# A change to a kernel

A Trainium2 kernel in raw Bass. Each change is traced through the code before it is run; then its result is given, and at the end why.

## The inputs

From the reference program:

~~~python
kernel_name = 'mk_adaln_d1_jaxref_r8_f7d8bc'
~~~

The reference program's inputs, by name, type and shape:

~~~text
L0_attn_x: float32 [16, 512, 128]
L0_attn_Win: float32 [128, 256]
L0_attn_bin_: float32 [256]
L0_attn_Bp: float32 [256, 16]
L0_attn_Cp: float32 [16, 256]
L0_attn_Dp: float32 [256]
L0_attn_Wout: float32 [256, 128]
L0_attn_bout: float32 [128]
L0_ffn_Wr: float32 [128, 8]
L0_ffn_br: float32 [8]
L0_ffn_W1: float32 [8, 128, 512]
L0_ffn_b1: float32 [8, 512]
L0_ffn_g1: float32 [8, 512]
L0_ffn_be1: float32 [8, 512]
L0_ffn_W2: float32 [8, 512, 128]
L0_ffn_b2: float32 [8, 128]
L0_ffn_g2: float32 [8, 128]
L0_ffn_be2: float32 [8, 128]
L0_c: float32 [16, 128]
L0_wmod: float32 [128, 768]
~~~

## The kernel

This version passes the check below. Parts that the changes do not touch are left out, as marked.

~~~python
from contextlib import ExitStack
import concourse.bass as bass
from concourse import mybir
def adaln_ssm_moe_kernel(nc, x_in, win_in, bin_in, bp_in, cp_in, dp_in, wout_in, bout_in, wr_in, br_in,
                         w1_in, b1_in, g1_in, be1_in, w2_in, b2_in, g2_in, be2_in, c_in, wmod_in, out):
    F32, F32R, BF16 = mybir.dt.float32, mybir.dt.float32r, mybir.dt.bfloat16
    I32, U32 = mybir.dt.int32, mybir.dt.uint32
    ALU = mybir.AluOpType
    ACT = mybir.ActivationFunctionType
    AX = mybir.AxisListType.X
    B, L, D = x_in.shape
    P = 128
    J = L // P
    T = B * L
    NT = T // P
    DI, NS = bp_in.shape
    CI = DI // P
    E, _, F = w1_in.shape
    CF = F // P
    TOPK = 2
    EPS = 1e-5
    DECAY = 0.9
    REGION = T + P
    EXPERT_TILES = TOPK * NT + E - 1
    SPARE = E * REGION
    NSPARE = EXPERT_TILES - TOPK * NT
    ROW = D + 2
    NOWHERE = 65536.0
    ROUND1_BATCHES = 4
    GROUP_ENDS = (ROUND1_BATCHES, 7, 10, 13, 14, 15, 16)
    ROUND1 = (ROUND1_BATCHES * J * TOPK * P - E * (P - 1)) // P
    ROUND2 = EXPERT_TILES - ROUND1
    assert ROUND1 % 8 == 0 and GROUP_ENDS[-1] == B and max(ROUND1, ROUND2) <= P
    assert D == P and B % 8 == 0 and E * CF == 4 * J * TOPK
    x_v = x_in.rearrange("b l d -> (b l) d").rearrange("(n p) d -> p n d", p=P)
    out_v = out.rearrange("b l d -> (b l) d").rearrange("(n p) d -> p n d", p=P)
    rows_d = nc.dram_tensor("expert_rows", (SPARE + NSPARE * P, ROW), F32, kind="Internal").ap()
    results_d = nc.dram_tensor("expert_results", (TOPK * T, D), F32, kind="Internal").ap()
    results_v = results_d.rearrange("(n p k) d -> p n (k d)", p=P, k=TOPK)
    sums_d = nc.dram_tensor("column_sums", (2, E, D), F32, kind="Internal").ap()
    shifts_d = nc.dram_tensor("expert_shifts", (E, 3 * D), F32, kind="Internal").ap()
    gates_d = nc.dram_tensor("gate_b_rows", (1, B * D), F32, kind="Internal").ap()
    with ExitStack() as ctx:
# ... lines 44 to 52 left out
        SLOTS = 8
        shifts = sb("shifts", [P, SLOTS, 3 * D])
        shifts_flat = shifts[:].rearrange("p n d -> p (n d)")
        gb_rows = sb("gb_rows", [P, B, D])
# ... lines 57 to 72 left out
        RESULTS = 8
# ... lines 74 to 78 left out
        mod = sb("mod", [P, 5, B])
# ... lines 80 to 89 left out
        means = gb_rows
# ... lines 91 to 98 left out
        before = sb("before", [P, P], BF16)
# ... lines 100 to 108 left out
        padding = sb("padding", [P, ROW])
# ... lines 110 to 117 left out
        assert L == F
# ... lines 119 to 130 left out
        RING = 5
        rows_ring = sb("rows_ring", [P, RING, J, ROW])
        rows = [rows_ring[:, k, :, :] for k in range(RING)]
# ... lines 134 to 136 left out
        hot = [sb(f"hot_{q}", [P, J, TOPK, E]) for q in range(2)]
        hots = [sb(f"hots_{q}", [P, J + 1, E], BF16) for q in range(2)]
        region = sb("region", [P, E], BF16)
        placed = [sb(f"placed_{q}", [P, J, TOPK, E]) for q in range(2)]
        slot = [sb(f"slot_{k}", [P, J, TOPK], I32) for k in range(RING)]
        GROUPS = len(GROUP_ENDS)
        EE = GROUPS * E
        cnt = sb("cnt", [P, EE])
        cnt_i = sb("cnt_i", [P, GROUPS, E], I32)
# ... lines 146 to 164 left out
        experts = sb("experts", [P, EXPERT_TILES], I32)
        tile_row = sb("tile_row", [P, EXPERT_TILES], I32)
        hrow = [sb(f"hrow_{n}", [P, ROW])[:] for n in range(SLOTS)]
# ... lines 168 to 173 left out
        sde = [sb(f"sde_{q}", [P, 2]) for q in range(2)]
        rse = [sb(f"rse_{q}", [P, 2]) for q in range(2)]
# ... lines 176 to 179 left out
        VS = 8
        vs = [wmod[:, (2 + n) * D:(3 + n) * D] for n in range(4)] + [sb(f"vs_{n}", [P, D])[:] for n in range(4, VS)]
        second_gains = [t[0:E, :] for t in vs[VS - 2:]]
        TARGETS = 32
        target = [sb(f"target_{n}", [P, 1], I32) for n in range(TARGETS)]
        gate = sb("gate", [P, TOPK, NT])
        COUNTS = slice(2 * J * E, 2 * J * E + E)
        y0g = n1
        ysum = n2
# ... lines 189 to 194 stand in the diff
        def tiles_for(b):
            return GROUP_ENDS[[b < end for end in GROUP_ENDS].index(True)] * J * TOPK + E - 1
        def piece_tile(b, j):
            return FIRST_COMBINED + 2 * (b * J + j)
        def pieces_at(i):
            return [(b, j) for b in range(EARLY) for j in range(J) if piece_tile(b, j) == i]
        assert all(tiles_for(b) + 11 <= piece_tile(b, 0) for b in range(EARLY))
        WIDE_UNTIL = 32
        xi_flat = [t[:].rearrange("p c l -> p (c l)") for t in xi]
        y += [xi_flat[0][:, n * D:(n + 1) * D] for n in range(RESULTS)]
        mix_flat = mixT_both[:].rearrange("p q l -> p (q l)")
        shift_rows = [shifts[:, n, :] for n in range(SLOTS)]
        shift_rows += [of[:, n * 3 * D:(n + 1) * 3 * D] for of in (xi_flat[1], mix_flat) for n in range(2)]
        shift_rows += [scan[0][:, 0:3 * D], scan[1][:, 0:3 * D], spare_gb[0][:, 0:3 * D], spare_gb[1][:, 0:3 * D].bitcast(F32)]
        def ring(i):
            return i % (2 * SLOTS) if i < WIDE_UNTIL else i % SLOTS
        def pair(i):
            return ring(i) // 2
        def pair_uses(i):
            return sum(pair(m) == pair(i) for m in range(min(i // 2 * 2 + 2, EXPERT_TILES)))
        def shift_lane(i):
            return ring(i) // 2 if i < WIDE_UNTIL else ring(i)
        def shift_uses(i):
            until = i // 2 * 2 + 2 if i < WIDE_UNTIL else i + 1
            return sum(shift_lane(m) == shift_lane(i) for m in range(until))
        def last_user(i):
            return max((m for m in range(i) if ring(m) == ring(i)), default=None)
# ... lines 222 to 225 left out
        late01 = {11: early01[1],
                  12: idle_rows[:, 0:J * TOPK * D].rearrange("p (j k) -> p j k", j=J),
                  13: idle_rows[:, J * TOPK * D:2 * J * TOPK * D].rearrange("p (j k) -> p j k", j=J),
                  14: mixT_both[:].rearrange("p q l -> p (q l)").rearrange("p (j k) -> p j k", j=J),
                  15: W2[:].rearrange("p e d -> p (e d)")[:, 0:J * TOPK * D].rearrange("p (j k) -> p j k", j=J)}
        late_gb = {11: second_gb[0], 12: second_gb[1], 13: early_gb[1], 14: second_gb[0], 15: early_gb[0]}
        late_total = {b: bank[b % 4][:].rearrange("p (j d) -> p j d", j=J) for b in range(EARLY, LAST)}
        assert EARLY == 11 and LAST == 15 and GROUP_ENDS[-2] == LAST
# ... lines 234 to 241 left out
        shifts_loaded = [sem(f"shifts_loaded{n}") for n in range(SLOTS)]
# ... lines 243 to 247 left out
        gb_stored, gb_loaded, b1_stored = sem("gb_stored"), sem("gb_loaded"), sem("b1_stored")
# ... lines 249 to 262 left out
        rows_stored = [sem(f"rows_stored{k}") for k in range(RING)]
        sums_done, sums_copied, sums_stored, sums_loaded, w2_ready = (
            sem("sums_done"), sem("sums_copied"), sem("sums_stored"), sem("sums_loaded"), sem("w2_ready"))
        count_done, counts_ready, table_step, spread_ready, spread_done, table_ready, padding_stored = (
            sem("count_done"), sem("counts_ready"), sem("table_step"), sem("spread_ready"), sem("spread_done"),
            sem("table_ready"), sem("padding_stored"))
        hrow_loaded = [sem(f"hrow_loaded{n}") for n in range(SLOTS)]
        (t3_done, h3hi_ready, h3lo_ready, h_done, r_ready, tr_done, rT_ready, y_done, stf_ready, v0_ready, v_ready, sty_ready,
         vg_ready, vs_ready, y_ready, target_ready) = [sem(n) for n in (
             "t3_done", "h3hi_ready", "h3lo_ready", "h_done", "r_ready", "tr_done", "rT_ready", "y_done", "stf_ready", "v0_ready",
             "v_ready", "sty_ready", "vg_ready", "vs_ready", "y_ready", "target_ready")]
        mve_ready, sde_ready, rse_ready = sem("mve_ready"), sem("sde_ready"), sem("rse_ready")
        results_stored = [sem(f"pair_of_results_stored{n}") for n in range(RESULTS)]
# ... lines 276 to 280 left out
        lead_ready, half_gate_ready, gates_ready, last_y_ready = sem("lead_ready"), sem("half_gate_ready"), sem("gates_ready"), sem("last_y_ready")
# ... lines 282 to 285 left out
        PER = 16 * J * TOPK
        def on(i, n):
            return not isinstance(i, int) or 0 <= i < n
        FIRST1, LAST1 = -2, B + 2
        SUMS_FROM, W2_FROM, W2_PIECES = 2, 12, 5
        W2_STEPS = -(-E * CF // W2_PIECES)
        TABLE1_FROM, TABLE1_WRITTEN = ROUND1_BATCHES + 4, ROUND1_BATCHES + 4
        TABLE2_STEPS = 13
        assert TABLE2_STEPS % 2 == 1 and TABLE2_STEPS + SLOTS <= ROUND1
        assert SUMS_FROM + E + 2 <= W2_FROM and W2_FROM + W2_STEPS <= LAST1 + 1
        TURN = 8
        FIRST2, LAST2 = -1, EXPERT_TILES + 4
        assert E == B // 2
        def stored(b, k):
            return -(-(b - k) // RING) * PER
        def norms(s):
            return slice(0 if on(s - 1, EXPERT_TILES) else 1, 2 if on(s - 4, EXPERT_TILES) else 1)
        def run(step, first):
            for s in range(first, LAST1 + 1):
                step(s, s % 2, s // 2, s % RING)
# ... lines 306 to 310 left out
        def tiles(b):
            return bass.ds(b * J, J)
        @block.sync
        def _(sp):
# ... lines 315 to 326 left out
            sp.dma_start(br[:], br_in.rearrange("(o e) -> o e", o=1).broadcast_to([P, E])).then_inc(small_loaded, 16)
# ... lines 328 to 350 left out
            sp.dma_start(gates_d.rearrange("o (b d) -> (o b) d", b=B), gb_raw[:]).then_inc(gb_stored, 16)
            sp.wait_ge(sums_copied, 2)
            sp.dma_start(sums_d, w2_sums).then_inc(sums_stored, 16)
            sp.dma_start(shifts_d[:, 0:D].rearrange("(o e) d -> o e d", o=1), w2_sums[0:1, :, :]).then_inc(shifts_stored, 16)
            sp.wait_ge(sums_stored, 16)
            sp.wait_ge(shifts_stored, 16)
            sp.dma_start(means[:, 0:E, :], sums_d[1:2].broadcast_to([P, E, D])).then_inc(sums_loaded, 16)
# ... lines 358 to 362 left out
            sp.wait_ge(dve_setup, SETUP_PADDING)
            for n in range(NSPARE):
                sp.dma_start(rows_d[SPARE + n * P:SPARE + (n + 1) * P, :], padding[:]).then_inc(spare_stored, 16)
            for n, src in ((0, g2_in), (1, be2_in)):
                sp.dma_start(second_gains[n], src).then_inc(second_gains_loaded, 16)
            sp.wait_ge(second_gains_loaded, 32)
            for n in range(2):
                sp.dma_start(shifts_d[:, (1 + n) * D:(2 + n) * D], second_gains[n]).then_inc(shifts_stored, 16)
# ... lines 371 to 408 stand in the diff
            for k in range(RING):
                sp.wait_ge(rows_stored[k], stored(B, k))
            def results_of(tiles_stored):
                for n in range(RESULTS):
                    last = max(i for i in range(tiles_stored) if pair(i) == n)
                    sp.wait_ge(results_stored[n], 16 * pair_uses(last))
            def load_early(b):
                if b == 0 or tiles_for(b) > tiles_for(b - 1):
                    results_of(tiles_for(b))
                if b >= 2:
                    sp.wait_ge(early_sum_ready, (b - 1) * J)
                sp.dma_start(early01[b % 2], results_v[:, tiles(b), :]).then_inc(early_loaded[b % 2], 16)
# ... lines 421 to 430 stand in the diff
                    store_early(STORED_AT[i])
            for b in range(EARLY - 2):
                if piece_tile(b, 0) + 23 >= EXPERT_TILES:
                    store_early(b)
            def load_late(b):
                results_of(tiles_for(b))
                sp.dma_start(late01[b], results_v[:, tiles(b), :]).then_inc(late_loaded[b], 16)
            sp.wait_ge(early_sum_ready, (EARLY - 1) * J)
# ... lines 439 to 453 left out
            def store_last(h):
                sp.wait_ge(last_out_ready, h + 1)
                half = slice(LAST * J + h * HALF, LAST * J + (h + 1) * HALF)
# ... lines 457 to 464 left out
        def _(pool):
            nc.gpsimd.iota(offs[:], pattern=[[1, P]], base=0, channel_multiplier=-1).then_inc(pool_consts, 1)
            nc.gpsimd.iota(iota_ei[:], pattern=[[1, E]], base=0, channel_multiplier=0).then_inc(pool_consts, 1)
            nc.gpsimd.iota(token_i[:], pattern=[[TOPK * P, NT]], base=0, channel_multiplier=TOPK).then_inc(pool_consts, 1)
# ... lines 469 to 472 left out
            for n in range(E // W1E):
                part = slice(n * W1E, (n + 1) * W1E)
# ... lines 475 to 477 left out
                for m in range(PIECES):
                    cut = slice(m * width, (m + 1) * width)
                    nc.gpsimd.tensor_copy(W1hi[:, part, cut], w1_raw[n % 2][:, :, cut]).then_inc(w1hi_ready, 1)
                for m in range(PIECES):
                    cut = slice(m * width, (m + 1) * width)
                    pool.wait_ge(w1hi_ready, n * PIECES + m + 1)
                    ins = nc.gpsimd.tensor_tensor(W1lo[:, part, cut], w1_raw[n % 2][:, :, cut], W1hi[:, part, cut], ALU.subtract)
                ins.then_inc(w1lo_ready, 1)
            def rows_of(b):
                pool.wait_ge(rows_ready, b + 1)
                pool.wait_ge(ids_ready, b + 1)
                pool.wait_ge(slot_ready, b + 1)
                pool.nop(nofuse=True)
            def store_rows(q, n):
                nc.gpsimd.indirect_dma_start(
                    out=rows_d, out_offset=bass.IndirectOffsetOnAxis(ap=slot[q][:, n // TOPK, n % TOPK:n % TOPK + 1], axis=0),
                    in_=rows[q][:, n // TOPK, :], in_offset=None).then_inc(rows_stored[q], 16)
            def store_batch(b, q):
                rows_of(b)
                for n in range(J * TOPK):
                    store_rows(q, n)
            def add_shift(i):
                k = ring(i)
                pool.wait_ge(vs_ready, i + 1)
                if last_user(i) is not None:
                    pool.wait_ge(results_stored[k // 2], 16 * pair_uses(last_user(i)))
                nc.gpsimd.tensor_tensor(wide(y[k]), wide(vs[i % VS]), wide(shift_rows[k][:, 2 * D:3 * D]), ALU.add).then_inc(y_ready, 1)
            def store_results(i):
                k = ring(i)
                pool.wait_ge(target_ready, i + 1)
                if i >= LAST_SHIFTED:
                    pool.wait_ge(last_y_ready, i + 1 - LAST_SHIFTED)
                else:
                    pool.wait_ge(y_ready, i + 1)
                pool.nop(nofuse=True)
                nc.gpsimd.indirect_dma_start(
                    out=results_d, out_offset=bass.IndirectOffsetOnAxis(ap=target[i % TARGETS][:], axis=0),
                    in_=y[k], in_offset=None, bounds_check=TOPK * T - 1, oob_is_err=False,
                ).then_inc(results_stored[k // 2], 16)
            for b in range(B - 2):
                store_batch(b, b % RING)
            rows_of(B - 2)
            for n in range(J * TOPK):
                store_rows((B - 2) % RING, n)
                if n % 2 == 1:
                    add_shift(n // 2)
            rows_of(B - 1)
            for n in range(J * TOPK):
                store_rows((B - 1) % RING, n)
                add_shift(J + n)
# ... lines 528 to 534 stand in the diff
                                        ALU.mult).then_inc(early_gb_ready, 1)
            def early_out_of(b, j):
                x_part = X[:, b * J + j:b * J + j + 1, :]
                pool.wait_ge(early_gb_ready, b * J + j + 1)
                nc.gpsimd.tensor_tensor(x_part, x_part, early_gb[b % 2][:, j:j + 1, :], ALU.add).then_inc(early_out_ready, 1)
            ADDED = J + J * TOPK
            for i in range(J):
                store_results(i)
            for i in range(ADDED, ADDED + ADDED // 2):
                add_shift(i)
                for n in range(2):
                    store_results(J + 2 * (i - ADDED) + n)
            BEHIND = ADDED + ADDED // 2
            for i in range(BEHIND, LAST_SHIFTED):
                for b, j in pieces_at(i):
                    early_gb_of(b, j)
                for b, j in pieces_at(i - 1):
                    if b < EARLY - 1:
                        early_out_of(b, j)
                add_shift(i)
                if i == BEHIND:
                    store_results(i - 2)
                store_results(i - 1)
            for i in range(LAST_SHIFTED - 1, EXPERT_TILES):
                store_results(i)
                if LAST_SHIFTED <= i < LAST_SHIFTED + J:
                    early_gb_of(EARLY - 1, i - LAST_SHIFTED)
            for j in range(J):
                early_out_of(EARLY - 1, j)
        @block.scalar
        def _(act):
            act.wait_ge(c_loaded, 16)
            nc.scalar.activation(c_act[:], c_sb[:], ACT.Silu).then_inc(act_setup, 1)
            act.wait_ge(dve_setup, SETUP_PADDING)
            for e in range(E):
                ins = nc.scalar.activation(b1_parts[:, e, :], padding[:, 0:1].broadcast_to([P, F]), ACT.Copy)
# ... lines 571 to 576 left out
            def normalise(b, dst, x_tiles, rs_, nm_, pieces):
                for j in pieces:
                    ins = nc.scalar.activation(dst[:, j:j + 1, :], X[:, bass.ds(b * J + j, 1), :], ACT.Identity,
# ... lines 580 to 582 left out
            def mixer_step(s, q, e, k):
# ... lines 584 to 588 left out
                if on(s - 2, B):
                    act.wait_ge(t2_done, s - 1)
                    nc.scalar.activation(h2T[q][:], bank[6][:], ACT.Identity, bias=mod[:, 3, bass.ds(s - 2, 1)],
                                         scale=mod[:, 4, bass.ds(s - 2, 1)]).then_inc(h2T_ready, 1)
# ... lines 593 to 600 left out
                if on(s + 1, B):
                    act.wait_ge(t1_done, s + 2)
                    nc.scalar.activation(h1T[1 - q][:], bank[0][:], ACT.Identity, bias=mod[:, 0, bass.ds(s + 1, 1)],
                                         scale=mod[:, 1, bass.ds(s + 1, 1)]).then_inc(h1T_ready, 1)
# ... lines 605 to 607 left out
                if on(s - 2, B):
                    act.wait_ge(back_done, s - 1)
                    k2 = (k - 2) % RING
                    if on(s - 2 - RING, B):
# ... lines 612 to 614 left out
                if on(s, B):
                    act.wait_ge(scan_ready, s + 1)
                    nc.scalar.activation(mixT[q][:], scan[q][:], ACT.Identity, bias=ga_bout[:, bass.ds(s, 1)],
                                         scale=mod[:, 2, bass.ds(s, 1)]).then_inc(mix_ready, 1)
# ... lines 619 to 643 left out
            def expert_step(s, n):
# ... lines 645 to 650 left out
                if on(s, EXPERT_TILES):
                    act.wait_ge(h_done, s + 1)
                    nc.scalar.activation(r[q][:], bank[1 + q][:], ACT.Relu).then_inc(r_ready, 1)
                if on(s - 3, EXPERT_TILES):
                    act.wait_ge(v0_ready, s - 2)
                    if on(s - 5, EXPERT_TILES):
                        act.wait_ge(vg_ready, s - 4)
                    nc.scalar.activation(v[1 - q][:], v0[1 - q], ACT.Relu).then_inc(v_ready, 1)
                if on(s - 1, EXPERT_TILES):
                    act.wait_ge(tr_done, s)
                    nc.scalar.activation(rT[1 - q][:], bank[3 * q][:], ACT.Copy).then_inc(rT_ready, 1)
                if on(s - 6, LAST_SHIFTED):
                    act.wait_ge(vg_ready, s - 5)
                    act.wait_ge(rse_ready, s - 2)
                    if on(s - 6 - VS, EXPERT_TILES):
                        act.wait_ge(y_ready, s - 5 - VS)
                    nc.scalar.activation(vs[(s - 6) % VS], vg[q][:], ACT.Copy, scale=rse[q][:, 1:2]).then_inc(vs_ready, 1)
                if on(s - 1, EXPERT_TILES) or on(s - 4, EXPERT_TILES):
                    both = norms(s)
                    act.wait_ge(mve_ready, s)
                    nc.scalar.activation(sde[q][:, both], mve[q][:, both, 1], ACT.Sqrt, bias=eps[:]).then_inc(sde_ready, 1)
                for b, j in pieces_at(s):
                    early_y0g(b, j)
                if s == EXPERT_TILES + 1:
                    late_y0g(EARLY, range(HALF))
                if s == EXPERT_TILES + 2:
                    late_y0g(EARLY, range(HALF, J))
# ... lines 678 to 691 left out
        def _(dve):
# ... lines 693 to 701 left out
            vec.tensor_scalar(base_e[:], iota_ei[:], float(REGION), None, ALU.mult)
            vec.tensor_copy(token[:], token_i[:])
            vec.tensor_scalar(own_tile[:], offs[:, 0:1], -1.0, None, ALU.mult)
            vec.memset(begin_row[:, EE:EE + 1], float(SPARE))
            vec.memset(hots[0][:, J, :], 0.0)
            vec.tensor_scalar(region[0:P // 2, :], iota_ei[0:P // 2, :], float(REGION // P - 1), None, ALU.mult)
            vec.tensor_scalar(region[P // 2:P, :], iota_ei[P // 2:P, :], float(REGION // P + 1), None, ALU.mult)
# ... lines 709 to 711 left out
            mark(vec.memset(padding[:], 0.0))
            dve.wait_ge(dve_setup, 1)
            mark(vec.memset(padding[:, D:D + 1], NOWHERE))
            assert done[0] == SETUP_PADDING
            dve.wait_ge(pe_setup, 1)
            mark(vec.tensor_copy(cT[:], bank[0][:, 0:B]))
            assert done[0] == SETUP_CT
            def first_mods():
# ... lines 720 to 725 left out
                assert done[0] == SETUP_MOD
# ... lines 727 to 737 left out
                assert done[0] == SETUP_GB
            def gains_setup():
# ... lines 740 to 743 left out
                assert done[0] == SETUP_SUMS
                dve.wait_ge(act_setup, 2)
                mark(vec.tensor_tensor(b1lo[:], b1f[:], b1hi[:], ALU.subtract))
                assert done[0] == SETUP_END
# ... lines 748 to 761 left out
            def own_first_row():
                table_step_done(vec.scalar_tensor_tensor(own_row[:], own_tile[:], float(P), own_hop[:], ALU.mult, ALU.add))
# ... lines 764 to 767 left out
            def round1_table(s, m):
# ... lines 769 to 775 left out
                if n == 0:
                    table_step_done(vec.tensor_scalar(nt_i[:, 0:E], cnt_i[:, 0, :], P.bit_length() - 1, None, ALU.logical_shift_right))
                if n == 1:
                    table_step_done(vec.tensor_copy(nt_f[:, 0:E], nt_i[:, 0:E]))
                if n == 2:
                    vec.tensor_copy(full[:, E:2 * E], nt_f[:, 0:E])
                    table_step_done(vec.tensor_scalar(jump[:, 0:E], nt_f[:, 0:E], -float(P), float(REGION), ALU.mult, ALU.add))
# ... lines 783 to 792 left out
                if n == 8:
                    table_step_done(vec.scalar_tensor_tensor(hop[:, 0:E], full[:, E:2 * E], float(ROUND1), ends[:, 0:E], ALU.add, ALU.subtract))
                if n == 9:
                    table_step_done(vec.scalar_tensor_tensor(full[:, 0:E], hop[:, 0:E], 0.0, full[:, E:2 * E], ALU.max, ALU.min))
            def round2_table(n):
                if n == 0:
                    dve.wait_ge(count_done, 1)
                    vec.tensor_copy(cnt_i[:, GROUPS - 1, :], bank[5][:, 0:E]).then_inc(counts_ready, 1)
                if n == 1:
                    dve.wait_ge(counts_ready, 1)
                if n > 1:
                    after_table_steps()
                if n == 1:
                    table_step_done(vec.tensor_scalar(cnt[:], cnt_i[:].rearrange("p g e -> p (g e)"), float(P - 1), None, ALU.add))
# ... lines 807 to 812 left out
                if n == 5:
                    vec.tensor_tensor(nt_f[:], full[:, E:E + EE], full[:, 0:EE], ALU.subtract)
                    table_step_done(vec.scalar_tensor_tensor(
                        begin_row[:, 0:EE].rearrange("p (g e) -> p g e", e=E), full[:, 0:EE].rearrange("p (g e) -> p g e", e=E), float(P),
                        base_e[:].rearrange("p (o e) -> p o e", o=1).broadcast_to([P, GROUPS, E]), ALU.mult, ALU.add))
                if n == 6:
                    table_step_done(vec.tensor_tensor(step_of[:], begin_row[:, 1:EE + 1], begin_row[:, 0:EE], ALU.subtract))
                if n == 7:
                    ends_of(EE)
                    table_step_done(vec.scalar_tensor_tensor(jump[:], nt_f[:], -float(P), step_of[:], ALU.mult, ALU.add))
# ... lines 823 to 827 left out
                    vec.tensor_reduce(own_turn[:], past[:, E - 1:EE - E:E], axis=AX, op=ALU.add)
                    own_first_row()
                if n == 11:
                    vec.tensor_tensor(own_row[:], own_row[:], begin_row[:, 0:1], ALU.add)
                    table_step_done(vec.scalar_tensor_tensor(own_e[:], own_turn[:], -float(E), own_e[:], ALU.mult, ALU.add))
                if n == 12:
                    spread_out()
            def write_table(of, begin, end):
# ... lines 836 to 842 stand in the diff
                ins = vec.bn_stats(st[b % 2][:, J + j, :], X[:, b * J + j:b * J + j + 1, :])
                if j == J - 1:
                    ins.then_inc(first_stats_ready, 1)
            def first_mv(b):
                dve.wait_ge(first_stats_ready, b + 1)
                dve.nop(nofuse=True)
                for j in range(J, 2 * J):
                    ins = vec.bn_aggr(mv[b % 2][:, j, :], st[b % 2][:, j, :])
# ... lines 851 to 858 left out
            def roots_of_1_and_2():
# ... lines 860 to 863 left out
                table_link(vec.tensor_scalar(rs12[:].bitcast(I32), ve12[:].bitcast(I32), -0.5, float(0x5F3759DF), ALU.mult, ALU.add))
# ... lines 865 to 874 left out
            def scale_w2(s, m):
                n = (s - W2_FROM) * W2_PIECES + m
                if 0 <= n < E * CF:
# ... lines 878 to 881 left out
                    if m == W2_PIECES - 1 or n == E * CF - 1:
                        ins.then_inc(w2_ready, 1)
            def copy_sums(half):
                part = slice(half * E // 2, (half + 1) * E // 2)
                dve.wait_ge(sums_done, half + 1)
                dve.wait_ge(b2_loaded, 16)
                vec.tensor_tensor(w2_sums[:, part, :], bank[4][0:2, :].rearrange("k (e d) -> k e d", d=D),
                                  b2_rows[:, part, :], ALU.add).then_inc(sums_copied, 1)
            def mixer_step(s, q, e, k):
                p = 1 - q
                both = slice(0 if on(s - 1, B) else J, 2 * J if on(s + 2, B) else J)
# ... lines 893 to 895 left out
                k3 = (k - 3) % RING
# ... lines 897 to 907 left out
                if on(c, B):
                    dve.wait_ge(logit_done, c + 1)
                    vec.tensor_tensor(logit[p][:], bank[7][:, 0:J * E].rearrange("p (j e) -> p j e", j=J),
                                      br[:].rearrange("p (o e) -> p o e", o=1).broadcast_to([P, J, E]),
# ... lines 912 to 930 left out
                if on(c, B):
                    dve.wait_ge(besti_ready, c + 1)
                    vec.tensor_tensor(
                        hot[p][:], iota_e[:].rearrange("p (a b e) -> p a b e", a=1, b=1).broadcast_to([P, J, TOPK, E]),
                        besti[p][:, :, 0:TOPK].rearrange("p j (k o) -> p j k o", o=1).broadcast_to([P, J, TOPK, E]),
                        ALU.is_equal).then_inc(hot_ready, 1)
                    if on(c - RING, B):
# ... lines 938 to 947 left out
                if on(a, B):
                    dve.wait_ge(x1_ready, s)
                    dve.nop(nofuse=True)
                    for j in range(J):
                        ins = vec.bn_stats(st[q][:, j, :], X[:, bass.ds(a * J + j, 1), :])
# ... lines 953 to 963 left out
                def square(n):
                    if any_norm:
                        dve.wait_ge(newton[0][2] if n else guess_ready, root)
                        vec.tensor_tensor(sq[q][:, both], rs[q][:, both], rs[q][:, both], ALU.mult).then_inc(newton[n][0], 1)
                def times_v(n):
                    if any_norm:
                        dve.wait_ge(newton[n][0], root)
                        vec.scalar_tensor_tensor(hv[q][:, both], sq[q][:, both], -0.5 * 0.375 ** 3 if n else 1.0, ve[q][:, both],
                                                 ALU.mult, ALU.mult).then_inc(newton[n][1], 1)
                def cube():
                    if any_norm:
                        dve.wait_ge(newton[0][1], root)
                        vec.scalar_tensor_tensor(sq[q][:, both], hv[q][:, both], 10.0 / 3.0, hv[q][:, both], ALU.subtract,
                                                 ALU.mult).then_inc(cube_ready, 1)
                def refine(n):
                    if any_norm:
# ... lines 980 to 983 left out
                        vec.scalar_tensor_tensor(rs[q][:, both], hv[q][:, both] if n else sq[q][:, both], 1.5 * 0.375 if n else 5.0,
                                                 rs[q][:, both], ALU.add, ALU.mult).then_inc(newton[n][2], 1)
                if any_norm:
# ... lines 987 to 990 left out
                    vec.tensor_scalar(ve[q][:, both], mv[q][:, both, 1], EPS, None, ALU.add).then_inc(ve_ready, 1)
                if following:
                    first_stats(s + 3, 2)
                if any_norm:
# ... lines 995 to 999 left out
                    vec.tensor_scalar(rs[q][:, both].bitcast(I32), ve[q][:, both].bitcast(I32), -0.5, float(0x5F3759DF),
# ... lines 1001 to 1007 left out
                if on(c, B):
                    dve.wait_ge(rank_done, c + 1)
                    if c in GROUP_ENDS[:-1]:
                        vec.tensor_copy(cnt_i[:, GROUP_ENDS.index(c), :], bank[7][:, COUNTS])
                    if c == TABLE1_WRITTEN:
                        write_table(bank[7], 0, ROUND1)
                    vec.tensor_tensor(placed[p][:], hot[p][:],
                                      bank[7][:, J * E:2 * J * E].rearrange("p (j o e) -> p j o e", j=J, o=1)
                                      .broadcast_to([P, J, TOPK, E]), ALU.mult).then_inc(placed_ready, 1)
# ... lines 1017 to 1033 left out
                if any_norm:
                    dve.wait_ge(newton[1][2], root)
                    vec.scalar_tensor_tensor(nm[q][:, both], mv[q][:, both, 0], -1.0, rs[q][:, both], ALU.mult,
                                             ALU.mult).then_inc(nm_ready, 1)
            first_norm(0)
            mixer_step(FIRST1, 0, FIRST1 // 2, FIRST1 % RING)
# ... lines 1040 to 1055 left out
            assert done[0] == SETUP_MIX
# ... lines 1057 to 1061 left out
            vec.tensor_tensor(lead[:], best[:, :, 0], best[:, :, 1], ALU.subtract).then_inc(lead_ready, 1)
            dve.wait_ge(table_ready, 1)
            def target_of(i, n):
                dve.wait_ge(hrow_loaded[n], (i + SLOTS - n) * (16 // SLOTS))
                if i >= TARGETS:
                    dve.wait_ge(results_stored[pair(i - TARGETS)], 16 * pair_uses(i - TARGETS))
                vec.tensor_scalar(target[i % TARGETS][:], hrow[n][:, D + 1:D + 2], tile_e[:, i:i + 1],
                                  hrow[n][:, D:D + 1], ALU.not_equal, ALU.add).then_inc(target_ready, 1)
            def last_y(i, p):
                k = ring(i)
                dve.wait_ge(vg_ready, i + 1)
                dve.wait_ge(rse_ready, i + 4)
                dve.wait_ge(results_stored[k // 2], 16 * pair_uses(last_user(i)))
                vec.scalar_tensor_tensor(wide(y[k]), wide(vg[p][:]), rse[p][:, 1:2], wide(shift_rows[k][:, 2 * D:3 * D]),
                                         ALU.mult, ALU.add).then_inc(last_y_ready, 1)
            def expert_step(s, n):
                q, p = n % 2, 1 - n % 2
                if s == TABLE2_STEPS + 1:
                    dve.wait_ge(spread_done, 2)
                    dve.wait_ge(y_done, TABLE2_STEPS - 1)
                    write_table(bank[5], ROUND1, EXPERT_TILES)
                    dve.wait_ge(table_ready, 2)
                if on(s - 3, EXPERT_TILES):
                    k3 = ring(s - 3)
                    dve.wait_ge(y_done, s - 2)
                    dve.wait_ge(shifts_loaded[shift_lane(s - 3)], 16 * shift_uses(s - 3))
                    dve.wait_ge(rse_ready, s - 2)
                    vec.scalar_tensor_tensor(wide(v0[p]), wide(bank[4 + p][:, 0:D]), rse[q][:, 0:1],
                                             wide(shift_rows[k3][:, 0:D]), ALU.mult, ALU.add).then_inc(v0_ready, 1)
                if on(s - 2, EXPERT_TILES) or on(s - 5, EXPERT_TILES):
                    both = norms(s - 1)
# ... lines 1093 to 1099 stand in the diff
                    if s - 5 >= LAST_SHIFTED:
                        last_y(s - 5, p)
                if on(s + 1, EXPERT_TILES):
                    dve.wait_ge(h3hi_ready, s + 2)
                    vec.tensor_tensor(h3lo[p][:], bank[6 + p][:, 0:P], h3hi[p][:], ALU.subtract).then_inc(h3lo_ready, 1)
                if on(s - 4, EXPERT_TILES):
                    dve.wait_ge(v_ready, s - 3)
                    dve.nop(nofuse=True)
                    vec.bn_stats(sty[q][:], v[q][:]).then_inc(sty_ready, 1)
                if on(s - 1, EXPERT_TILES):
                    dve.wait_ge(r_ready, s)
                    dve.nop(nofuse=True)
# ... lines 1112 to 1118 left out
                if on(s - 3, EXPERT_TILES):
                    target_of(s - 3, (n - 3) % SLOTS)
# ... lines 1121 to 1151 left out
                        dve.wait_ge(late_gb_ready, b - 1 - EARLY)
                    ins = vec.scalar_tensor_tensor(ysum[b % 2][:, j, :], late01[b][:, j, D:2 * D],
                                                   gate[:, 1, b * J + j:b * J + j + 1], y0g[b % 2][:, j, :], ALU.mult, ALU.add)
                    if b < LAST:
                        ins.then_inc(early_sum_ready, 1)
                if b == LAST:
                    ins.then_inc(last_sum_ready, 1)
            run_tiles(expert_step)
# ... lines 1160 to 1166 stand in the diff
                    dve.wait_ge(late_total_done, 1)
                vec.tensor_tensor(late_gb[b], ysum[b % 2][:], gb_rows[:, b:b + 1, :].broadcast_to([P, J, D]),
                                  ALU.mult).then_inc(late_gb_ready, 1)
            late_gb_of(EARLY)
            for b in range(EARLY + 1, LAST):
                late_sum(b, range(J))
                late_gb_of(b)
            dve.wait_ge(early_out_ready, EARLY * J)
            for h in range(2):
                part = slice(h * HALF, (h + 1) * HALF)
# ... lines 1177 to 1179 left out
                vec.tensor_tensor(late_gb[LAST][:, part, :], ysum[LAST % 2][:, part, :],
                                  gb_rows[:, LAST:B, :].broadcast_to([P, HALF, D]), ALU.mult).then_inc(last_gb_ready, 1)
                dve.wait_ge(last_gb_ready, h + 1)
                vec.tensor_tensor(x_part, x_part, late_gb[LAST][:, part, :], ALU.add).then_inc(last_out_ready, 1)
        @block.tensor
        def _(pe):
# ... lines 1186 to 1189 left out
            def keep_busy(times):
                for _ in range(times):
# ... lines 1192 to 1219 left out
            def transpose_batch(to, of):
                for j in range(J):
                    ins = tr(bank[to][:, j * P:(j + 1) * P], of(j), ident[:])
                return ins
            def mixer_step(s, q, e, k):
# ... lines 1225 to 1237 left out
                if on(s - 3, B):
# ... lines 1239 to 1247 left out
                    mm(acc, ones[:], region[:].rearrange("p (o e) -> p o e", o=1).broadcast_to([P, J, E]), start=False, stop=False)
                    for j in range(J - 1):
                        mm(acc[:, j + 1:J, :], ones[:], hots[p][:, j:j + 1, :].broadcast_to([P, J - 1 - j, E]),
# ... lines 1251 to 1253 left out
                    mm(acc, ones[:], hots[p][:, J:J + 1, :].broadcast_to([P, J, E]),
# ... lines 1255 to 1286 left out
            pe.wait_ge(w2_ready, W2_STEPS)
            pe.wait_ge(w1lo_ready, E // W1E)
            pe.wait_ge(b1_stored, 32)
            pe.wait_ge(table_ready, 1)
            expert_of = {}
            def load_expert(i):
                _, values = nc.values_load_multi_w_load_instructions(
                    experts[0:1, i:i + 1], engines=(mybir.EngineType.PE,), min_val=0, max_val=E - 1,
                    skip_runtime_bounds_check_because="a count of experts, cut off at E - 1")
                expert_of[i] = values[0]
            def expert_step(s, n):
                q, p = n % 2, 1 - n % 2
                if on(s + 1, EXPERT_TILES):
                    row_slot = (n + 1) % SLOTS
                    pe.wait_ge(hrow_loaded[row_slot], (s + 1 + SLOTS - row_slot) * (16 // SLOTS))
                    tr(bank[6 + p][:, 0:P], hrow[row_slot][:, 0:D], ident[:]).then_inc(t3_done, 1)
                if on(s, EXPERT_TILES):
                    e = expert_of[s]
# ... lines 1305 to 1308 left out
                    mm(h, onesr[:], b1_parts[:, bass.ds(e, 1), :], start=True, stop=False)
                    mm(h, h3hi[q][:], W1hi[:, bass.ds(e, 1), :], start=False, stop=False)
                    mm(h, h3hi[q][:], W1lo[:, bass.ds(e, 1), :], start=False, stop=False)
                    mm(h, h3lo[q][:], W1hi[:, bass.ds(e, 1), :], start=False, stop=True).then_inc(h_done, 1)
# ... lines 1313 to 1319 left out
                if on(s - 2, EXPERT_TILES):
                    e2 = expert_of[s - 2]
# ... lines 1322 to 1328 left out
                    for ch in range(CF):
                        ins = mm(acc, rT[q][:, ch * P:(ch + 1) * P], W2[:, bass.ds(e2 * CF + ch, 1), :],
                                 start=(ch == 0), stop=(ch == CF - 1))
                    ins.then_inc(y_done, 1)
                if s == TABLE2_STEPS + 2:
                    pe.wait_ge(table_ready, 2)
# ... lines 1335 to 1361 left out
~~~

## The check

Each version is built for the chip and then run in the instruction-level simulator with its race detector on. The run must end, and the outputs must be finite and agree with the reference within bounds. A version can fail by a data race, a semaphore race, a deadlock, NaN or inf, wrong values, a read of memory that it has not written, or a refusal by the build. The simulator fills memory that was never written with NaN and refuses most reads of bytes that still belong to an earlier tile. The race detector takes semaphore waits and drains, with what follows from them, as order. Queue order serves between TensorE's matmuls and transposes, except in the row-tile case below; on another engine it does not order a compute instruction's write after an earlier compute instruction's read, whatever the distance. It also counts as data races, when nothing orders them, two engines on one PSUM bank and 32-partition quadrant, reads included; two matmuls from different row tiles of one tiling mode into one bank and quadrant; and two Pool instructions in which different Q7 cores both read or both write the same 16 partitions, the cores being counted from each operand's start partition. A wait on an engine's compute instruction covers its earlier compute instructions. Most reads of SBUF or PSUM bytes last written under another tensor's name are refused, padding included.

## Change 1, to the kernel above

~~~diff
--- before.py
+++ after.py
@@ -189,6 +189,7 @@
         EARLY_TURN = 6
         EARLY = EXPERT_TILES // 8 + 1 - EARLY_TURN
         FIRST_COMBINED = 50
+        GB_PARTS = 4
         LAST = B - 1
         HALF = J // 2
         LAST_SHIFTED = EXPERT_TILES - 5
@@ -371,38 +372,60 @@
             sp.wait_ge(shifts_stored, 48)
             sp.wait_ge(w1lo_ready, E // W1E)
             sp.wait_ge(table_ready, 1)
-            starts = [sp.value_load(tile_row[0:1, n:n + 1], min_val=0, max_val=SPARE + (NSPARE - 1) * P) for n in range(SLOTS)]
+            AT_ONCE = 4
+            row_of, expert_of = {}, {}
+            def load_row_numbers(i):
+                ids = range(i, min(i + AT_ONCE, EXPERT_TILES))
+                _, values = nc.values_load_multi_w_load_instructions(
+                    tile_row[0:1, i:ids[-1] + 1], engines=(mybir.EngineType.SP,), min_val=0, max_val=SPARE + (NSPARE - 1) * P,
+                    skip_runtime_bounds_check_because="cut off at the first and the last row where the table is written")
+                row_of.update(zip(ids, values))
+            def load_expert_numbers(i):
+                ids = range(i, min(i + AT_ONCE, EXPERT_TILES))
+                _, values = nc.values_load_multi_w_load_instructions(
+                    experts[0:1, i:ids[-1] + 1], engines=(mybir.EngineType.SP,), min_val=0, max_val=E - 1,
+                    skip_runtime_bounds_check_because="a count of experts, cut off at E - 1")
+                expert_of.update(zip(ids, values))
+            for n in range(0, SLOTS, AT_ONCE):
+                load_row_numbers(n)
             for k in range(RING):
                 sp.wait_ge(rows_stored[k], stored(ROUND1_BATCHES, k))
-            def load_rows(i, n, start):
-                sp.dma_start(hrow[n], rows_d[bass.ds(start, P), :]).then_inc(hrow_loaded[n], 16)
+            def load_rows(i, n):
+                sp.dma_start(hrow[n], rows_d[bass.ds(row_of[i], P), :]).then_inc(hrow_loaded[n], 16)
             SHIFT_LAG = SLOTS // 2
             def load_shifts(i):
-                e = sp.value_load(experts[0:1, i:i + 1], min_val=0, max_val=E - 1)
+                if i % AT_ONCE == 0:
+                    load_expert_numbers(i)
                 if i == SLOTS:
                     sp.wait_ge(b1_stored, 32)
                 if last_user(i) is not None:
                     sp.wait_ge(y_ready, last_user(i) + 1)
-                sp.dma_start(shift_rows[ring(i)], shifts_d[bass.ds(e, 1), :].broadcast_to([P, 3 * D])).then_inc(shifts_loaded[shift_lane(i)], 16)
+                sp.dma_start(shift_rows[ring(i)], shifts_d[bass.ds(expert_of[i], 1), :].broadcast_to([P, 3 * D])).then_inc(shifts_loaded[shift_lane(i)], 16)
             def load_next(i):
-                start = sp.value_load(tile_row[0:1, i:i + 1], min_val=0, max_val=SPARE + (NSPARE - 1) * P)
+                if i % AT_ONCE == 0:
+                    load_row_numbers(i)
                 sp.wait_ge(t3_done, i + 1 - SLOTS)
                 sp.wait_ge(target_ready, i + 1 - SLOTS)
-                load_rows(i, i % SLOTS, start)
+                load_rows(i, i % SLOTS)
                 load_shifts(i - SHIFT_LAG)
             for n in range(SLOTS):
-                load_rows(n, n, starts[n])
+                load_rows(n, n)
             for n in range(SLOTS - SHIFT_LAG):
                 load_shifts(n)
-            sp.wait_ge(gb_stored, 16)
-            sp.wait_ge(w2_ready, W2_STEPS)
-            sp.dma_start(gb_rows[:], gates_d.rearrange("o (b d) -> o b d", b=B).broadcast_to([P, B, D])).then_inc(gb_loaded, 16)
-            sp.wait_ge(counts_ready, 1)
-            for e in range(E):
-                n = sp.value_load(cnt_i[0:1, GROUPS - 1, e:e + 1], min_val=0, max_val=T)
-                sp.dma_start(rows_d[bass.ds(n + e * REGION, P), :], padding[:]).then_inc(padding_stored, 16)
+            count_of = {}
+            def store_padding(e):
+                if e == 0:
+                    sp.wait_ge(counts_ready, 1)
+                if e % AT_ONCE == 0:
+                    _, values = nc.values_load_multi_w_load_instructions(
+                        cnt_i[0:1, GROUPS - 1, e:e + AT_ONCE], engines=(mybir.EngineType.SP,), min_val=0, max_val=T)
+                    count_of.update(zip(range(e, e + AT_ONCE), values))
+                sp.dma_start(rows_d[bass.ds(count_of[e] + e * REGION, P), :], padding[:]).then_inc(padding_stored, 16)
+            PADDED_AT = ROUND1 - E
             for i in range(SLOTS, ROUND1):
                 load_next(i)
+                if i >= PADDED_AT:
+                    store_padding(i - PADDED_AT)
             sp.wait_ge(table_ready, 2)
             sp.wait_ge(spare_stored, 16 * NSPARE)
             sp.wait_ge(padding_stored, 16 * E)
@@ -421,10 +444,20 @@
             def store_early(b):
                 sp.wait_ge(early_out_ready, (b + 1) * J)
                 sp.dma_start(out_v[:, tiles(b), :], X[:, tiles(b), :]).then_inc(out_stored, 16)
+            def load_gb(n):
+                part = slice(n * B // GB_PARTS, (n + 1) * B // GB_PARTS)
+                if n == 0:
+                    sp.wait_ge(gb_stored, 16)
+                    sp.wait_ge(w2_ready, W2_STEPS)
+                sp.dma_start(gb_rows[:, part, :], gates_d.rearrange("o (b d) -> o b d", b=B)[:, part, :].broadcast_to(
+                    [P, B // GB_PARTS, D])).then_inc(gb_loaded, 16)
+            GB_AT = {ROUND1 + 6 + 2 * n: n for n in range(GB_PARTS)}
             STORED_AT = {piece_tile(b, 0) + 23: b for b in range(EARLY - 2)}
             LOADED_AT = {piece_tile(b, 0) + 1: b for b in range(EARLY)}
             for i in range(ROUND1, EXPERT_TILES):
                 load_next(i)
+                if i in GB_AT:
+                    load_gb(GB_AT[i])
                 if i in LOADED_AT:
                     load_early(LOADED_AT[i])
                 if i in STORED_AT:
@@ -528,7 +561,7 @@
             def early_gb_of(b, j):
                 pool.wait_ge(early_sum_ready, b * J + j + 1)
                 if b == 0 and j == 0:
-                    pool.wait_ge(gb_loaded, 16)
+                    pool.wait_ge(gb_loaded, 16 * GB_PARTS)
                 if b >= 2:
                     pool.wait_ge(early_out_ready, (b - 2) * J + j + 1)
                 nc.gpsimd.tensor_tensor(early_gb[b % 2][:, j:j + 1, :], ysum[b % 2][:, j:j + 1, :], gb_rows[:, b:b + 1, :],
@@ -836,7 +869,7 @@
                 tile_of, row_of = of[:, P:P + end - begin], of[:, 2 * P:2 * P + end - begin]
                 vec.tensor_copy(tile_e[:, begin:end], tile_of)
                 vec.tensor_scalar(experts[:, begin:end], tile_of, float(E - 1), None, ALU.min)
-                vec.tensor_copy(tile_row[:, begin:end], row_of).then_inc(table_ready, 1)
+                vec.tensor_scalar(tile_row[:, begin:end], row_of, 0.0, float(SPARE + (NSPARE - 1) * P), ALU.max, ALU.min).then_inc(table_ready, 1)
             def first_stats(b, j):
                 if j == 0:
                     dve.wait_ge(x_loaded[b * XL // B] if b else first_x_loaded, 16)
@@ -1093,7 +1126,7 @@
                     dve.wait_ge(sde_ready, s - 1)
                     if on(s - 7, LAST_SHIFTED):
                         dve.wait_ge(vs_ready, s - 6)
-                    vec.reciprocal(rse[p][:, both], sde[p][:, both]).then_inc(rse_ready, 1)
+                    nc.gpsimd.tensor_scalar(rse[p][:, both], sde[p][:, both], 0.0, -1.0, ALU.add, ALU.pow).then_inc(rse_ready, 1)
                 if on(s - 5, EXPERT_TILES):
                     vec.scalar_tensor_tensor(wide(vg[p][:]), wide(v[p][:]), mve[p][:, 1, 0:1], wide(shift_rows[ring(s - 5)][:, D:2 * D]),
                                              ALU.subtract, ALU.mult).then_inc(vg_ready, 1)
@@ -1160,7 +1193,7 @@
             def late_gb_of(b):
                 dve.wait_ge(early_sum_ready, (b + 1) * J)
                 if b == EARLY:
-                    dve.wait_ge(gb_loaded, 16)
+                    dve.wait_ge(gb_loaded, 16 * GB_PARTS)
                 if b == 13:
                     dve.wait_ge(early_out_ready, (EARLY - 1) * J)
                 if b == 14:
~~~

### Trace

1. The diff in order.
 - Constants: adds `GB_PARTS = 4`.
 - SP table reads: `value_load` of `tile_row`, `experts` and `cnt_i` becomes multi-loads of 4; `load_rows` takes its row from `row_of`.
 - SP padding stores: moved from before the `range(SLOTS, ROUND1)` loop into it, with the `counts_ready` wait; semaphore `padding_stored`.
 - SP `gb_rows` load: moved into the round 2 loop, cut in 4 parts; semaphore `gb_loaded` ends at 64.
 - Pool and DVE: waits on `gb_loaded` become `16 * GB_PARTS`.
 - `write_table`: the copy into `tile_row` becomes a max and min clamp.
 - DVE `expert_step`: `vec.reciprocal(rse[p]...)` becomes `nc.gpsimd.tensor_scalar(...)` with `ALU.pow`, incrementing `rse_ready`.

2. Sizes. From `E * CF == 4 * J * TOPK`, `L == F` (so CF = J), E = 8, and `E == B // 2` gives B = 16. A `bank` row split into `p (j d)` with j = J and d = 128 fills 512 fp32 for J = 4. Then T = 8192, NT = 64, EXPERT_TILES = 128 + 7 = 135, ROUND1 = (4096 - 1016) // 128 = 24. LAST_SHIFTED = 130 and EARLY = 16 + 1 - 6 = 11, which agrees with the assert.

3. Does a batched row load read entries of `tile_row` before they are written? The prologue loads groups 0..3 and 4..7 after `sp.wait_ge(table_ready, 1)`, which covers 0..23. In the loop i = 8, 12, 16 and 20 load groups ending at 23. At i = 24 the group 24..27 is read after `sp.wait_ge(table_ready, 2)`. Since 24 is a multiple of 4, no group straddles the rounds. The last group begins at 132 and is cut to 132..134. This closes.

4. Are the expert groups equally safe? `load_shifts(0..3)` runs in the prologue, loading 0..3 at i = 0. `load_next(8)` calls `load_shifts(4)`, which loads 4..7; `load_next(23)` calls `load_shifts(19)`. Group 20..23 is read at i = 24, inside round 1's table, and group 24..27 at i = 28, after table 2. `load_next(134)` reaches 130, whose group 128..131 is loaded. The calls after the loop for 131..134 are in left-out lines; if they use `load_shifts`, 132 opens its own group. No fault is visible.

5. Can the moved padding close a cycle? PADDED_AT = 24 - 8 = 16, so i = 16..23 stores e = 0..7, and e = 0 and e = 4 read four counts each from `cnt_i[0:1, GROUPS - 1, ...]`. All eight stores are issued before `sp.wait_ge(padding_stored, 16 * E)` = 128. The wait `counts_ready` >= 1 needs `round2_table(0)`, which depends on `count_done` and not on the padding. At that point `load_next(16)` has already issued tile 16, so the tile pipeline has work up to there, and TABLE2_STEPS is 13. The caller of `round2_table` is left out, but the assert `TABLE2_STEPS + SLOTS <= ROUND1` (21 <= 24) leaves no visible cycle.

6. Are the four `gb_rows` parts complete before they are read? GB_AT = {30: 0, 32: 1, 34: 2, 36: 3}; parts are batches 0..3, 4..7, 8..11, 12..15. Part 0 waits `gb_stored` and `w2_ready`, so `means = gb_rows` is no longer needed by the W2 scaling. Later parts follow on the same issuing queue after those waits. Consumers wait for 64, the full total of four increments of 16, so partial completions from several DMAs cannot satisfy it early. `early_gb_of(0, 0)` sits at tile 50, and 36 precedes it. This closes.

7. Is the clamp legal? `row_of` is an fp32 PSUM read into SBUF int32, with limits 0 and SPARE + (NSPARE - 1) * P. SPARE = 8 * 8320 = 66560 and NSPARE = 7 give 67328, below 2^24 and so exact in fp32. The instruction still carries the `table_ready` increment. This closes.

8. The replaced reciprocal. The new line is
 `nc.gpsimd.tensor_scalar(rse[p][:, both], sde[p][:, both], 0.0, -1.0, ALU.add, ALU.pow).then_inc(rse_ready, 1)`.
 Arithmetically, (sde + 0.0) to the power -1 is the reciprocal. Both operands are SBUF tensors, so the Pool ban on PSUM is not touched. The question is where the instruction runs. It is written inside `def expert_step` under the function whose argument is `dve`, so it is issued while the Vector program is being traced, yet it names the Pool engine. The waits before it, `dve.wait_ge(sde_ready, s - 1)` and `dve.wait_ge(vs_ready, s - 6)`, belong to the Vector queue and not to Pool.

9. Who increments `rse_ready`? In the printed lines, only this instruction does. Its users include `dve.wait_ge(rse_ready, s - 2)` before `v0`, `act.wait_ge(rse_ready, s - 2)` before `vs`, and `last_y`. The Trainium skill's big-picture page says each engine has its own instruction stream and program counter. Two placements are conceivable.
 (a) The Pool instruction lies in the Vector's part of the block, which Pool's program never enters. Then `rse_ready` stays at 0.
 (b) It is appended to Pool's own stream, in trace order. The Pool function is traced before the scalar and vector ones, so it comes after all of Pool's printed work.

10. Follow (b) on Pool. Its stream stores batches 0..13, then in batch 14 issues `store_rows` and, at n = 1, `add_shift(0)`, which does `pool.wait_ge(vs_ready, 1)`. That `vs` activation is at ScalarE step s = 6: `act.wait_ge(rse_ready, s - 2)` = 4. Four increments need four of the new Pool instructions, all queued behind `add_shift(0)`. Pool waits on ScalarE and ScalarE waits on Pool. In (a) the same wait is never satisfied either.

11. Follow the Vector queue for the first trip. At s = 3, `on(s - 3, ...)` holds and `dve.wait_ge(rse_ready, 1)` comes before the `v0` instruction. With the reciprocal on Vector it had been issued at s = 2. Now Vector issues nothing for it and stands at value 0. No `v0`, hence no `v_ready`, no `vg` and no `vs`. PE, ScalarE and SP then run out of satisfied waits: `target_ready` stops, so `load_next` stops too.

12. Could a data race be met before the stop? Under (b), the Pool read of `sde` would lack its own wait on `sde_ready`, but that instruction is never reached, as Pool is held at `add_shift(0)`. Under (a) it never runs. The race is hidden behind the stop. A build refusal for an instruction of another engine inside the Vector function, or for `pow` on Pool, is possible; the Trainium skill does not say, and no printed line shows such a check.

13. Weighing. The batched loads, the moved padding, the split `gb_rows` load and the clamp all close on printed lines. The reciprocal on Pool inside the Vector function leaves `rse_ready` at 0 on every schedule, with Vector at its `rse_ready` wait at s = 3 and Pool at `vs_ready` in `add_shift(0)`. The forecast is a deadlock; a refusal by the build ranks second.

Verdict before the run: it deadlocks (chance of passing: 4 in 100).

### Result

The version was refused by the build.

~~~text
AssertionError: tensor_scalar on nc.gpsimd: op0=add and op1=pow must each be one of bypass, add, subtract, mult, max, min, is_equal, is_gt, is_ge, is_le, is_lt, the Pool engine's TENSOR_SCALAR op set (neuron-cc: NCC_IXCG966 "Instruction engine check failed (Pool)"; a bit-vector op pair is a Vector-engine-only form there, NCC_IBIR766). not_equal and the bit-vector ops run on nc.vector.tensor_scalar; divide, pow, mod and abs_max on neither engine's tensor_scalar
  line 724, in adaln_ssm_moe_kernel: @block.vector
  line 1192, in _: run_tiles(expert_step)
  line 309, in run_tiles: step(s, s % TURN)
  line 1129, in expert_step: nc.gpsimd.tensor_scalar(rse[p][:, both], sde[p][:, both], 0.0, -1.0, ALU.add, ALU.pow).then_inc(rse_ready, 1)
~~~

## Trying a fix

The build refuses `nc.gpsimd.tensor_scalar(rse[p][:, both], ..., ALU.add, ALU.pow)`, line 1129 of the failing version. `op0=add` is in the Pool set; `op1=pow` is not. The message puts divide and pow on neither engine's `tensor_scalar`, so changing only the engine or choosing divide would not help. The change set this off by replacing `vec.reciprocal`. A repair has to supply 1 / `sde` once per turn, with `rse_ready` raised by an instruction behind the existing `dve.wait_ge(sde_ready, s - 1)` and `vs_ready` waits. `vec.reciprocal` does both, in the Vector queue that holds those waits. The other new `tensor_scalar`, into `tile_row`, uses max and min on Vector and stands. So only this line is restored; the batched loads, moved padding, split `gb_rows` load and clamp stay.

~~~diff
--- before.py
+++ after.py
@@ -1127,5 +1127,5 @@
                     if on(s - 7, LAST_SHIFTED):
                         dve.wait_ge(vs_ready, s - 6)
-                    nc.gpsimd.tensor_scalar(rse[p][:, both], sde[p][:, both], 0.0, -1.0, ALU.add, ALU.pow).then_inc(rse_ready, 1)
+                    vec.reciprocal(rse[p][:, both], sde[p][:, both]).then_inc(rse_ready, 1)
                 if on(s - 5, EXPERT_TILES):
                     vec.scalar_tensor_tensor(wide(vg[p][:]), wide(v[p][:]), mve[p][:, 1, 0:1], wide(shift_rows[ring(s - 5)][:, D:2 * D]),
~~~

The refused operation is gone, and `rse_ready` again rises once per Vector turn behind its own waits, so `v0`, `vs` and `last_y` get the order of the passing kernel. What remains new is on SP: three multi-loads with their registers, the `counts_ready` wait at tile 16, and `gb_loaded` reaching 64. Steps 3 to 7 hold on printed lines. The remaining risk is a limit or check of the multi-loads, or a left-out user of `gb_loaded` or `starts`. Chance of passing: 88 in 100.

The patched version passed the check.

The run confirms that the version builds and passes with `vec.reciprocal` back; it was not run on a chip. Not all that remains new is on SP, as the try said: the clamp in `write_table` is on Vector, and the waits on `gb_loaded` are on Pool and Vector. Nor do steps 4 and 5 rest on printed lines alone: the calls of `load_shifts` for 131 to 134 and the caller of `round2_table` are left out. The patch cures the fault and adds no order. It gives up the move of the reciprocal to Pool. The batched loads, moved padding, split `gb_rows` load and clamp passed together, so none of them was tested alone. No other printed line has the slip.

## Why change 1 failed

The rule comes from the message: `op0` and `op1` of a `tensor_scalar` on `nc.gpsimd` are each checked against the Pool engine's own set. The check belongs to the call, so it acts while the kernel function is traced, before any wait could be executed. What protected the line before the change was its form: `vec.reciprocal` is an instruction of its own on Vector and takes no operation pair.

On a chip. The build refuses this version, so no program exists and nothing reaches a chip.

The trace in hindsight. Step 8 went wrong. It checked the arithmetic of `ALU.add, ALU.pow` and that the operands are in SBUF, then moved to the engine placement as if the operation pair were legal for Pool. Step 12 raised `pow` on Pool and put it aside for want of a printed check, and step 13 wrongly forecast a deadlock and ranked the refusal second. Step 13 also said that the batched loads and the moved padding close on printed lines, although steps 4 and 5 had named left-out lines that they rest on. A refusal in building precedes any deadlock, so it had to be settled first. The visible hint was a power operation in a Pool instruction form that the printed kernel uses nowhere: its printed Pool arithmetic is `tensor_copy`, `iota` and `tensor_tensor` with subtract, add or mult.

The deadlock of steps 9 to 11 was never put to a run. The patched version does not have it, since its `vec.reciprocal` increments `rse_ready` from the Vector queue.

The sizes in step 2 recount correctly, and the patched version's pass agrees with steps 3 to 7.

To carry over. When a change writes an instruction as a `tensor_scalar` or moves one to another engine, check `op0` and `op1` against what `tensor_scalar` accepts on that engine before following semaphores; by the message, `pow` and `divide` are accepted on neither Pool nor Vector.
